# A change to a kernel

A Trainium2 kernel in raw Bass. Each change is traced through the code before it is run; then its result is given, and at the end why.

## The inputs

From the reference program:

~~~python
kernel_name = 'mk_metaformer_d2_conv_nchw256_c907f2'
~~~

The reference program's inputs, by name, type and shape:

~~~text
x: float32 [1, 256, 64, 64]
L0_conv_w_qkv: float32 [768, 256]
L0_conv_w_proj: float32 [256, 256]
L0_conv_temperature: float32 [8, 1, 1]
L0_ffn_router_w: float32 [8, 256]
L0_ffn_w1: float32 [8, 256, 256]
L0_ffn_b1: float32 [8, 256]
L0_ffn_w2: float32 [8, 256, 256]
L0_ffn_b2: float32 [8, 256]
L1_conv_theta_w: float32 [128, 256]
L1_conv_theta_b: float32 [128]
L1_conv_phi_w: float32 [128, 256]
L1_conv_phi_b: float32 [128]
L1_conv_g_w: float32 [128, 256]
L1_conv_g_b: float32 [128]
L1_conv_wz_w: float32 [256, 128]
L1_conv_wz_b: float32 [256]
L1_ffn_Wg: float32 [256, 8]
L1_ffn_bg: float32 [8]
L1_ffn_W1: float32 [8, 256, 1024]
L1_ffn_b1: float32 [8, 1024]
L1_ffn_W2: float32 [8, 1024, 256]
L1_ffn_b2: float32 [8, 256]
~~~

## The kernel

This version passes the check below. Parts that the changes do not touch are left out, as marked.

~~~python
from contextlib import ExitStack
import concourse.bass as bass
from concourse import mybir
F32 = mybir.dt.float32
F16 = mybir.dt.float16
BF16 = mybir.dt.bfloat16
I32 = mybir.dt.int32
ACT = mybir.ActivationFunctionType
ALU = mybir.AluOpType
AX = mybir.AxisListType
ds = bass.ds
P = 128
# ... lines 13 to 15 left out
S = HW * HW
NT = S // P
GT = 4
NG = NT // GT
HEADS = 8
DH = D // HEADS
# ... lines 22 to 42 left out
def semaphore(nc, name):
# ... lines 44 to 62 left out
def make_qkv(nc, x_dram, w_dram, temp_dram, ident32, ident16, xc, wn, tau, qk, vs):
# ... lines 64 to 70 left out
    with ctx:
# ... lines 72 to 280 left out
        def _(pe):
# ... lines 282 to 292 left out
            def project(g):
                for i in range(GT):
                    t = g * GT + i
                    if t >= 2:
                        pe.wait_ge(raw_ready, t - 1)
                    if t >= NV:
                        pe.wait_ge(v_low, t - NV + 1)
                    n = 0
                    for k in range(KB):
                        for xx, ww in ((xh, wh), (xl, wh), (xh, wl)):
                            lhs = tokens(xx, k, t)
                            pe.matmul(pqk[t % 2][:, :], lhs, ww[:, k, 0:QK], start=(n == 0), stop=(n == 5))
                            last = pe.matmul(pv[t % NV][:, 0:D], lhs, ww[:, k, QK:QK + D], start=(n == 0), stop=(n == 5))
                            n += 1
                    last.then_inc(qkv_ready, 1)
# ... lines 308 to 318 left out
            for g in range(NG):
                project(g)
                if g + 2 < NG:
                    turn(g + 2)
def attention(nc, qk, vs, tau, ident16, aout, sorted_rows):
    ctx = ExitStack()
    with ctx:
# ... lines 326 to 383 left out
        def _(pool):
# ... lines 385 to 387 left out
            def divide(c):
                pool.wait_ge(sum_step, c + 1)
                image = aout[:, :, :].rearrange("p k (r h d) -> p (k r) h d", h=HEADS, d=DH)
                pool.tensor_tensor(image[:, ds((c % NCH) * SPT, SPT), ds(c // NCH, 1), :].squeeze(2), osum[:, :, :],
# ... lines 392 to 488 left out
        def _(dve):
# ... lines 490 to 509 left out
            def invert(c):
                dve.wait_ge(out_taken, c + 3)
                dve.reciprocal(rec[:, :], osb[:, :, 2 * DH]).then_inc(rec_ready, 1)
# ... lines 513 to 523 left out
            def step(c, before=True):
                for g in range(NGRP):
                    low(c, g)
                    if before and g == 5:
                        invert(c - 1)
# ... lines 529 to 531 left out
            invert(HEADS * NCH - 1)
# ... lines 533 to 606 left out
def turn_and_split_weights(nc, name, weights, ident32):
    N = len(weights)
    ctx = ExitStack()
    with ctx:
# ... lines 611 to 613 left out
        pt = [ctx.enter_context(nc.psum_tensor(name + f"pt{i}", [P, 512], F32)) for i in range(N)]
# ... lines 615 to 1112 left out
        py = [ps(f"py{u}", [P, 512]) for u in range(2)]
# ... lines 1114 to 1297 left out
def combine_experts(nc, name, tok, weights, y_dram, ident32, out_dram):
# ... lines 1299 to 1302 left out
    with ctx:
        got = [ctx.enter_context(nc.sbuf_tensor(name + f"got{b}", [P, GC, TOP * D], F32)) for b in range(NB)]
        outc = ctx.enter_context(nc.sbuf_tensor(name + "outc", [P, KB, S], F32))
        pt = [ctx.enter_context(nc.psum_tensor(name + f"pt{u}", [P, KB, 256], F32)) for u in range(2)]
        arrived = [semaphore(nc, name + f"arrived{b}") for b in range(NB)]
        added = semaphore(nc, name + "added")
# ... lines 1309 to 1313 left out
        def fetch(eng, q):
            if q >= NB:
                eng.wait_ge(added, TOP * GC * (q - NB + 1))
            eng.dma_start(got[q % NB][:, :, :], src[:, q * GC:(q + 1) * GC, :]).then_inc(arrived[q % NB], 16)
        @block.vector
        def _(dve):
            for t in range(NT):
                if t % GC == 0:
                    dve.wait_ge(arrived[t // GC % NB], 16 * (t // GC // NB + 1))
                for c in range(TOP):
                    if t or c:
                        dve.wait_ge(added, TOP * t + c)
                    dve.scalar_tensor_tensor(out=tok[:, t, :], in0=got[t // GC % NB][:, t % GC, c * D:(c + 1) * D],
                                             scalar=weights[c][:, t:t + 1], in1=tok[:, t, :], op0=ALU.mult,
                                             op1=ALU.add).then_inc(added, 1)
        @block.tensor
        def _(pe):
            for n in range(PAIRS):
                pe.wait_ge(added, 2 * TOP * (n + 1))
# ... lines 1333 to 1376 left out
def layer1_start(nc, tok, shares, y_dram, theta_w, phi_w, g_w, wz_w, tb_dram, pb_dram, gb_dram, zb_dram, ident32, wh, wl,
# ... lines 1378 to 1380 left out
    NPT = 4
# ... lines 1382 to 1384 left out
    with ctx:
# ... lines 1386 to 1416 left out
        added = sem("added")
# ... lines 1418 to 1444 left out
        def _(sp):
            for q in range(NG):
                if q >= NB:
                    sp.wait_ge(added, TOP * GT * (q - NB + 1))
# ... lines 1449 to 1510 left out
        def _(dve):
            def combine(q):
                dve.wait_ge(arrived[q % NB], 16 * (q // NB + 1))
                for c in range(TOP):
                    for i in range(GT):
                        t = q * GT + i
                        if c:
                            dve.wait_ge(added, q * TOP * GT + i + 1)
                        dve.scalar_tensor_tensor(out=tok[:, t, :], in0=got[q % NB][:, i, c * D:(c + 1) * D],
                                                 scalar=shares[c][:, t:t + 1], in1=tok[:, t, :], op0=ALU.mult,
                                                 op1=ALU.add).then_inc(added, 1)
                for i in range(GT):
                    t = q * GT + i
                    dve.wait_ge(added, q * TOP * GT + GT + i + 1)
# ... lines 1525 to 1538 left out
            def lows(q):
                for i in range(GT):
# ... lines 1541 to 1544 left out
                    image = pt[t % NPT][:, :, :].rearrange("p k (r x a) -> p k x r a", r=2, a=2)
                    dve.tensor_reduce(xp[:, :, t * R32:(t + 1) * R32], image, AX.XY, ALU.max).then_inc(pooled, 1)
# ... lines 1547 to 1649 left out
def nonlocal_and_dispatch(nc, qh, ql, kh, kl, gh, gl, zw, zb, prob, pth, ptl, tok, stats, consts, gate_dram, gate_bias_dram,
# ... lines 1651 to 1661 left out
    with ctx:
# ... lines 1663 to 1681 left out
        bias = sb("bias", [P, E_N])
        b1n = sb("b1n", [E_N * NF, P])
        xn = [sb(f"xn{u}", [P, D]) for u in range(NX)]
        xt = [sb(f"xt{u}", [P, 2 * KB, P], F16) for u in range(2)]
        rows = sb("rows", [P, RING, RW])
        halves = rows[:, :, :].bitcast(F16)
        tails = rows[:, :, D:RW]
        val = sb("val", [P, TG, E_N])
        tmp = sb("tmp", [P, TG, E_N])
        hot = sb("hot", [P, TOP, TG, E_N])
        masks = [sb(f"masks{u}", [P, 1 + TG, E_N], F16) for u in range(2)]
        prod = sb("prod", [P, TOP, TG, E_N])
        best = sb("best", [P, TOP, NT])
        gap = sb("gap", [P, NT])
        code = sb("code", [P, TOP, TG])
        place = sb("place", [P, TOP, TG])
        slots = [sb(f"slots{u}", [P, TOP, TG], I32) for u in range(2)]
        cnt = sb("cnt", [P, E_N])
        over = sb("over", [P, E_N, S // ET])
        stops = [sb(f"stops{u}", [P, E_N]) for u in range(2)]
        tiles = sb("tiles", [P, E_N])
        past = sb("past", [P, MAXT, E_N])
        owner = sb("owner", [P, MAXT])
        begin = sb("begin", [P, MAXT])
        score = [ctx.enter_context(nc.psum_tensor(f"nd_score{u}", [P, M_KEYS], F32)) for u in range(2)]
        turned = ctx.enter_context(nc.psum_tensor("nd_turned", [P, M_KEYS], F32))
        both = ps("both")
        small = ps("small")
        outp = both[:, 0:C1]
        proj = both[:, C1:C1 + D]
        px = small[:, 0:2 * KB * P // 2].bitcast(F16).rearrange("p (q c) -> p q c", c=P)
        pl = small[:, 256:256 + TG * E_N].rearrange("p (t e) -> p t e", e=E_N)
        ranks = lambda t: small[:, 288 + t * E_N:288 + TG * E_N].rearrange("p (t e) -> p t e", e=E_N)
        pt = small[:, 320:320 + E_N]
        pb = small[:, 384:384 + E_N * NF]
        s_ready = sem("s_ready")
        max_ready = sem("max_ready")
        exp_ready = sem("exp_ready")
        t_ready = sem("t_ready")
        hi_ready = sem("hi_ready")
        lo_ready = sem("lo_ready")
        o_ready = sem("o_ready")
        rec_ready = sem("rec_ready")
        m3_ready = sem("m3_ready")
        half_ready = sem("half_ready")
        halves_ready = sem("halves_ready")
        z_ready = sem("z_ready")
        added = sem("added")
        counted = sem("counted")
        gathered = sem("gathered")
        scaled = sem("scaled")
        gate_in = sem("gate_in")
        b_in = sem("b_in")
        b_turned = sem("b_turned")
        xn_ready = sem("xn_ready")
        row_high = sem("row_high")
        row_ready = sem("row_ready")
        row_turned = sem("row_turned")
        xt_ready = sem("xt_ready")
        multiplied = sem("multiplied")
        step = sem("step")
        tail_ready = sem("tail_ready")
        ranked = sem("ranked")
        totalled = sem("totalled")
        slots_ready = sem("slots_ready")
        gap_exped = sem("gap_exped")
        sent = [sem(f"sent{i}") for i in range(RING)]
        w1_in = [sem(f"w1_in{j}") for j in range(KB)]
        w1_high = sem("w1_high")
        w1_split = sem("w1_split")
        w2_in = [sem(f"w2_in{j}") for j in range(3)]
        w2_high = sem("w2_high")
        w2_split = sem("w2_split")
        block = ctx.enter_context(nc.Block())
        tiles_of = lambda g: range(g * TG, g * TG + TG)
        in_group = lambda g: slice(g * TG, g * TG + TG)
        TICKS = range(NT + 7)
        due = lambda r, i: (r - i) // TG if (r - i) % TG == 0 and 0 <= (r - i) // TG < NGR else None
        w1_part = lambda r: (r // 4, r // 2 % 2, slice(r % 2 * WF // 2, (r % 2 + 1) * WF // 2))
        scaled_w1 = lambda r: staged[2][:, r % 2 * WF // 2:(r % 2 + 1) * WF // 2]
# ... lines 1762 to 1768 stand in the diff
            with nc.allow_non_contiguous_dma(reason="the gate's few weights"):
                src = gate_dram.rearrange("(k p) e -> p k e", p=P)
                for k in range(KB):
                    sp.dma_start(gate[:, k, :], src[:, k, :]).then_inc(gate_in, 16)
            sp.dma_start(bias[:, :], gate_bias_dram.partition_broadcast(P)).then_inc(gate_in, 16)
            sp.dma_start(b1n[:, :], b1_dram.rearrange("e (n p) -> (e n) p", p=P)).then_inc(b_in, 16)
            for e in range(E_N):
                for j in range(KB):
                    if e:
                        sp.wait_ge(w1_high, 4 * (e - 1) + 2 * j + 2)
                    sp.dma_start(staged[j][:, :], w1_dram[e].rearrange("(k p) f -> p k f", p=P)[:, j, :]
                                 ).then_inc(w1_in[j], 16)
            for i in range(NW2):
                if i < KB:
                    sp.wait_ge(w1_high, 4 * (E_N - 1) + 2 * i + 2)
                elif i == KB:
                    sp.wait_ge(w1_split, NT)
                else:
                    sp.wait_ge(w2_split, i - 2)
                src = w2_dram[i // 2].rearrange("(n p) d -> p n d", p=P)[:, i % 2 * WF // D:(i % 2 + 1) * WF // D, :]
                sp.dma_start(w2_wide(i), src).then_inc(w2_in[i % 3], 16)
        @block.vector
        def _(dve):
            n = 0
            def link(ins):
                nonlocal n
                n += 1
                ins.then_inc(step, 1)
                dve.wait_ge(step, n)
                return n
            def maxima(r):
                dve.wait_ge(s_ready, r + 1)
                dve.tensor_reduce(negmax[r % 4][:, :], score[r % 2][:, :], AX.X, ALU.max, negate=True).then_inc(max_ready, 1)
            def add(r):
                dve.wait_ge(z_ready, r + 1)
                dve.scalar_tensor_tensor(out=tok[:, r, :], in0=proj, scalar=1.0 / W_SCALE, in1=tok[:, r, :], op0=ALU.mult,
                                         op1=ALU.add).then_inc(added, 1)
                dve.wait_ge(added, r + 1)
                dve.bn_stats(stats[:, r, :], tok[:, r, :]).then_inc(counted, 1)
            def gather(r):
                dve.wait_ge(counted, r + 1)
                dve.bn_aggr(mv[:, r, :], stats[:, r, :]).then_inc(gathered, 1)
            def low(r):
                dve.wait_ge(hi_ready, r + 1)
                dve.tensor_tensor(ptl[r % 2], turned[:, :], pth[r % 2], ALU.subtract).then_inc(lo_ready, 1)
            def invert(r):
                dve.wait_ge(exp_ready, r + 1)
                dve.reciprocal(rec[r % 4][:, :], den[r % 4][:, :]).then_inc(rec_ready, 1)
            def scales(g):
                c = in_group(g)
                y, bits = rstd[:, c], rstd[:, c].bitcast(I32)
                dve.wait_ge(gathered, TG * (g + 1))
                link(dve.tensor_scalar(var[:, :], mv[:, c, 1], LN_T_EPS, None, ALU.add))
                link(dve.tensor_scalar(shifted[:, :], var[:, :].bitcast(I32), 1, None, ALU.logical_shift_right))
                link(dve.tensor_scalar(bits, shifted[:, :], -1.0, ROOT_MAGIC, ALU.mult, ALU.add))
                link(dve.tensor_scalar(var[:, :], var[:, :], -0.5, None, ALU.mult))
                for i in range(3):
                    link(dve.tensor_tensor(newton[:, :], y, y, ALU.mult))
                    link(dve.tensor_tensor(newton[:, :], newton[:, :], var[:, :], ALU.mult))
                    link(dve.scalar_tensor_tensor(out=y, in0=newton[:, :], scalar=1.5, in1=y, op0=ALU.add, op1=ALU.mult))
                dve.scalar_tensor_tensor(out=shift[:, c], in0=mv[:, c, 0], scalar=-1.0, in1=y, op0=ALU.mult,
                                         op1=ALU.mult).then_inc(scaled, 1)
            def prepare(t):
                row = halves[:, t % RING, :]
                dve.wait_ge(xn_ready, t + 1)
                if t >= RING:
                    dve.wait_ge(sent[t % RING], 16 * TOP * (t // RING))
                dve.tensor_copy(row[:, 0:D], xn[t % NX][:, :]).then_inc(row_high, 1)
                dve.wait_ge(row_high, t + 1)
                dve.tensor_tensor(row[:, D:2 * D], xn[t % NX][:, :], row[:, 0:D], ALU.subtract).then_inc(row_ready, 1)
            per_tile = lambda x: x.unsqueeze(2).broadcast_to([P, TG, E_N])
            per_expert = lambda x: x[:, :].unsqueeze(1).broadcast_to([P, TG, E_N])
            def choose(i, g):
                link(dve.tensor_reduce(best[:, i, in_group(g)], val[:, :, :], AX.X, ALU.max))
                link(dve.tensor_tensor(tmp[:, :, :], val[:, :, :], per_tile(best[:, i, in_group(g)]), ALU.is_equal))
                link(dve.tensor_tensor(tmp[:, :, :], tmp[:, :, :], per_expert(first), ALU.mult))
                marks[g, "code", i] = link(dve.tensor_reduce(code[:, i, :], tmp[:, :, :], AX.X, ALU.max))
                link(dve.tensor_tensor(hot[:, i, :, :], per_expert(first), per_tile(code[:, i, :]), ALU.is_equal))
            def first_choice(g):
                dve.wait_ge(multiplied, TG * (g + 1))
                if g:
                    dve.wait_ge(tail_ready, g)
                marks[g, "taken"] = link(dve.tensor_tensor(val[:, :, :], pl, per_expert(bias), ALU.add))
                choose(0, g)
            def second_choice(g):
                link(dve.scalar_tensor_tensor(out=val[:, :, :], in0=hot[:, 0, :, :], scalar=-BIG, in1=val[:, :, :],
                                              op0=ALU.mult, op1=ALU.add))
                choose(1, g)
                marks[g, "mask"] = link(dve.tensor_tensor(masks[g % 2][:, 1:1 + TG, :], hot[:, 0, :, :], hot[:, 1, :, :],
                                                          ALU.add))
                with nc.allow_low_precision(reason="counts of at most one for each tile"):
                    marks[g, "seen"] = link(dve.tensor_reduce(masks[(g + 1) % 2][:, 0, :], masks[g % 2][:, :, :]
                                                              .rearrange("p t e -> p e t"), AX.X, ALU.add))
            def places(g):
                dve.wait_ge(ranked, g + 1)
                marks[g, "ranked"] = link(dve.tensor_tensor(
                    prod[:, :, :, :], ranks(0).unsqueeze(1).broadcast_to([P, TOP, TG, E_N]), hot[:, :, :, :], ALU.mult))
                link(dve.tensor_reduce(place[:, :, :], prod[:, :, :, :], AX.X, ALU.add))
                if g >= 2:
                    for t in tiles_of(g - 2):
                        dve.wait_ge(sent[t % RING], 16 * TOP * (t // RING + 1))
                dve.tensor_copy(slots[g % 2][:, :, :], place[:, :, :]).then_inc(slots_ready, 1)
            def tables():
                dve.wait_ge(totalled, 1)
                link(dve.tensor_copy(cnt[:, :], pt))
                OV = [P, E_N, S // ET]
                link(dve.tensor_tensor(over[:, :, :], cnt[:, :].unsqueeze(2).broadcast_to(OV),
                                       steps[:, :].unsqueeze(1).broadcast_to(OV), ALU.is_gt))
                link(dve.tensor_reduce(tiles[:, :], over[:, :, :], AX.X, ALU.add))
                link(dve.tensor_copy(stops[0][:, :], tiles[:, :]))
                b, d = 0, 1
                while d < E_N:
                    dve.tensor_copy(stops[1 - b][:, 0:d], stops[b][:, 0:d])
                    link(dve.tensor_tensor(stops[1 - b][:, d:E_N], stops[b][:, d:E_N], stops[b][:, 0:E_N - d], ALU.add))
                    b, d = 1 - b, 2 * d
                OW = [P, MAXT, E_N]
                link(dve.tensor_tensor(past[:, :, :], tile_no[:, :].unsqueeze(2).broadcast_to(OW),
                                       stops[b][:, :].unsqueeze(1).broadcast_to(OW), ALU.is_ge))
                link(dve.tensor_reduce(owner[:, :], past[:, :, :], AX.X, ALU.add))
                link(dve.tensor_tensor(past[:, :, :], past[:, :, :], tiles[:, :].unsqueeze(1).broadcast_to(OW), ALU.mult))
                link(dve.tensor_reduce(begin[:, :], past[:, :, :], AX.X, ALU.add))
                dve.tensor_scalar(tile_expert[:, :], owner[:, :], float(E_N - 1), None, ALU.min)
                dve.tensor_scalar(tile_code[:, :], owner[:, :], -1.0, float(E_N), ALU.mult, ALU.add)
                link(dve.tensor_tensor(begin[:, :], tile_no[:, :], begin[:, :], ALU.subtract))
                link(dve.tensor_scalar(begin[:, :], begin[:, :], float(ET), None, ALU.mult))
                link(dve.scalar_tensor_tensor(out=begin[:, :], in0=owner[:, :], scalar=float(REGION), in1=begin[:, :],
                                              op0=ALU.mult, op1=ALU.add))
                link(dve.tensor_scalar(tile_row[:, :], begin[:, :], float(E_N * REGION), None, ALU.min))
            def shares():
                w = [x[:, :] for x in weights]
                dve.wait_ge(gap_exped, 1)
                link(dve.tensor_scalar(w[0], gap[:, :], 1.0, None, ALU.add))
                link(dve.reciprocal(w[0], w[0]))
                link(dve.tensor_tensor(w[1], w[0], gap[:, :], ALU.mult))
            def w2_low(i):
                dve.wait_ge(w2_high, i + 1)
                dve.scalar_tensor_tensor(out=w2_to(1, i), in0=w2_wide(i), scalar=W_SCALE, in1=w2_to(0, i), op0=ALU.mult,
                                         op1=ALU.subtract).then_inc(w2_split, 1)
            link(dve.memset(masks[0][:, 0, :], 0.0))
            maxima(0)
            maxima(1)
            low(0)
            invert(0)
            maxima(2)
            low(1)
            dve.wait_ge(gate_in, 16 * (KB + 1))
            link(dve.tensor_scalar(gate[:, :, :], gate[:, :, :], W_SCALE, None, ALU.mult))
            link(dve.tensor_scalar(bias[:, :], bias[:, :], W_SCALE, None, ALU.mult))
            link(dve.tensor_copy(gates[:, 0, :, :], gate[:, :, :]))
            marks["gates"] = link(dve.tensor_tensor(gates[:, 1, :, :], gate[:, :, :], gates[:, 0, :, :], ALU.subtract))
            dve.wait_ge(b_turned, 1)
            marks["b1"] = link(dve.tensor_copy(b1t[:, :, :], pb.rearrange("p (e n) -> p e n", n=NF)))
# ... lines 1921 to 1928 stand in the diff
                g = due(r, 6)
                if g is not None:
                    prepare(TG * g)
                g = due(r, 7)
                if g is not None:
                    prepare(TG * g + 2)
                    prepare(TG * g + 3)
# ... lines 1936 to 1947 stand in the diff
                g = due(r, 6)
                if g is not None:
                    prepare(TG * g + 1)
                g = due(r, 9)
                if g is not None:
                    second_choice(g)
                for i in range(w2_before(r - 1), w2_before(r)):
                    w2_low(i)
            marks["gap"] = link(dve.tensor_tensor(gap[:, :], best[:, 1, :], best[:, 0, :], ALU.subtract))
            tables()
            shares()
            dve.wait_ge(w2_split, NW2)
        @block.scalar
        def _(act):
            def exps(r):
                act.wait_ge(max_ready, r + 1)
                if r >= 2:
                    act.wait_ge(t_ready, r - 1)
                if r >= 4:
                    act.wait_ge(m3_ready, r - 3)
                act.activation(prob[r % 2], score[r % 2][:, :], ACT.Exp, bias=negmax[r % 4][:, 0:1],
                               accum_out=den[r % 4][:, 0:1]).then_inc(exp_ready, 1)
            def high(r):
                act.wait_ge(t_ready, r + 1)
                if r >= 2:
                    act.wait_ge(o_ready, r - 1)
                act.activation(pth[r % 2], turned[:, :], ACT.Copy).then_inc(hi_ready, 1)
            def image(r):
                act.wait_ge(o_ready, r + 1)
                act.wait_ge(rec_ready, r + 1)
                if r >= 2:
                    act.wait_ge(halves_ready, r - 1)
                act.activation(m3[r % 2][:, :], outp, ACT.Copy, scale=rec[r % 4][:, 0:1]).then_inc(m3_ready, 1)
            def w1_to_high(r):
                e, j, c = w1_part(r)
                act.wait_ge(w1_in[j], 16 * e + 16)
                if r >= 2:
                    act.wait_ge(w1_split, r - 1)
                act.activation(scaled_w1(r), staged[j][:, c], ACT.Copy, scale=W_SCALE)
                act.activation(w1[:, e, 0, j, c], staged[j][:, c], ACT.Copy, scale=W_SCALE).then_inc(w1_high, 1)
            def w2_to_high(i):
                act.wait_ge(w2_in[i % 3], 16 * (i // 3 + 1))
                act.wait_ge(z_ready, NT)
                act.activation(w2_to(0, i), w2_wide(i), ACT.Copy, scale=W_SCALE).then_inc(w2_high, 1)
            def normed(t):
                act.wait_ge(scaled, t // TG + 1)
                if t >= NX:
                    act.wait_ge(row_ready, t - NX + 1)
                act.activation(xn[t % NX][:, :], tok[:, t, :], ACT.Identity, bias=shift[:, t:t + 1],
                               scale=rstd[:, t:t + 1]).then_inc(xn_ready, 1)
            def take(t):
                act.wait_ge(row_turned, t + 1)
                act.activation(xt[t % 2][:, :, :], px, ACT.Copy).then_inc(xt_ready, 1)
            def tail(g):
                s0 = g * TG % RING
                act.wait_ge(step, marks[g, "code", 0])
                act.wait_ge(row_ready, TG * (g + 1))
                act.activation(tails[:, s0:s0 + TG, 0], code[:, 0, :], ACT.Copy)
                act.activation(tails[:, s0:s0 + TG, 1:1 + NR], tok2[:, in_group(g)].unsqueeze(2).broadcast_to([P, TG, NR]),
                               ACT.Copy).then_inc(tail_ready, 1)
            exps(0)
            exps(1)
# ... lines 2010 to 2018 stand in the diff
                    take(TG * g + 1)
                g = due(r, 8)
                if g is not None:
                    take(TG * g + 3)
                if r + 2 < NT:
                    high(r + 2)
                g = due(r, 7)
                if g is not None:
# ... lines 2027 to 2032 stand in the diff
                    normed(TG * g + 1)
                g = due(r, 6)
                if g is not None:
                    normed(TG * g + 2)
                    normed(TG * g + 3)
                g = due(r, 9)
                if g is not None:
                    tail(g)
                if r < NT:
                    w1_to_high(r)
                for i in range(w2_before(r - 1), w2_before(r)):
                    w2_to_high(i)
            act.wait_ge(step, marks["gap"])
            act.activation(gap[:, :], gap[:, :], ACT.Exp, scale=1.0 / W_SCALE).then_inc(gap_exped, 1)
        @block.tensor
        def _(pe):
            def scores(r):
                if r >= 2:
                    pe.wait_ge(exp_ready, r - 1)
                of_row = lambda x: x[:, :].rearrange("p (i r) -> p r i", r=R1)[:, r, :]
                rh, rl = of_row(qh), of_row(ql)
                for m in range(2):
                    c = slice(m * 512, (m + 1) * 512)
                    to = score[r % 2][:, c]
                    pe.matmul(to, rh, kh[:, c], start=True, stop=False)
                    pe.matmul(to, rh, kl[:, c], start=False, stop=False)
                    last = pe.matmul(to, rl, kh[:, c], start=False, stop=True)
                last.then_inc(s_ready, 1)
            def turn(r):
                pe.wait_ge(exp_ready, r + 1)
                if r:
                    pe.wait_ge(lo_ready, r)
                for m in range(MT):
                    c = slice(m * P, (m + 1) * P)
                    last = pe.transpose(turned[:, c], prob[r % 2][:, c], ident32[:, :])
                last.then_inc(t_ready, 1)
# ... lines 2069 to 2075 stand in the diff
                    pe.matmul(outp, pth[r % 2][:, c], gl[:, m, :], start=False, stop=False)
                    last = pe.matmul(outp, ptl[r % 2][:, c], gh[:, m, :], start=False, stop=(m == MT - 1))
# ... lines 2078 to 2083 stand in the diff
                pe.matmul(proj, ones[0:1, :], zb[0], start=False, stop=False)
                pe.matmul(proj, ones[0:1, :], zb[1], start=False, stop=True).then_inc(z_ready, 1)
            def turn_row(t):
                pe.wait_ge(row_ready, t + 1)
                if t % TG == 0 and t:
                    pe.wait_ge(step, marks[t // TG - 1, "ranked"])
                for q in range(2 * KB):
                    last = pe.transpose(px[:, q, :], halves[:, t % RING, q * P:(q + 1) * P], ident16[:, :])
                last.then_inc(row_turned, 1)
            def mult(t):
                pe.wait_ge(xt_ready, t + 1)
                k8 = 0
                for q in range(2 * KB):
                    for w in range(2):
                        last = pe.matmul(pl[:, t % TG, :], xt[t % 2][:, q, :], gates[:, w, q % KB, :], start=(k8 == 0),
                                         stop=(k8 == 4 * KB - 1), skip_group_check=True)
                        k8 += 1
                last.then_inc(multiplied, 1)
            def rank(g):
                pe.wait_ge(step, marks[g, "mask"])
                every = lambda x, k: x.unsqueeze(1).broadcast_to([P, k, E_N])
                mask = masks[g % 2]
                pe.matmul(ranks(0), below[:, :], mask[:, 1:1 + TG, :], start=True, stop=False, skip_group_check=True)
                for t in range(TG):
                    pe.matmul(ranks(t), ones[:, :], every(mask[:, t, :], TG - t), start=False, stop=False,
                              skip_group_check=True)
                pe.matmul(ranks(0), ones[:, :], every(base[:, :], TG), start=False, stop=True, skip_group_check=True
                          ).then_inc(ranked, 1)
            scores(0)
            scores(1)
            pe.wait_ge(b_in, 16)
            pe.transpose(pb, b1n[:, :], ident32[0:E_N * NF, 0:E_N * NF]).then_inc(b_turned, 1)
            turn(0)
            scores(2)
            turn(1)
            times_g(0)
            pe.wait_ge(step, marks["b1"])
            for r in TICKS:
                if r + LOOKED < NT:
                    scores(r + LOOKED)
                g = due(r, 10)
                if g is not None:
                    rank(g)
                g = due(r, 7)
                if g is not None:
                    mult(TG * g)
                    turn_row(TG * g + 1)
# ... lines 2131 to 2138 stand in the diff
                if g is not None:
                    mult(TG * g + 1)
                    turn_row(TG * g + 2)
                if r + 1 < NT:
                    times_g(r + 1)
                g = due(r, 7)
                if g is not None:
                    mult(TG * g + 2)
                    turn_row(TG * g + 3)
                g = due(r, 6)
                if g is not None:
                    turn_row(TG * g)
            pe.wait_ge(step, marks[NGR - 1, "ranked"])
            pe.matmul(pt, ones[:, :], masks[NGR % 2][:, 0, :], start=True, stop=True, skip_group_check=True
                      ).then_inc(totalled, 1)
        @block.gpsimd
        def _(pool):
            def split(r):
                pool.wait_ge(m3_ready, r + 1)
                if r >= 2:
                    pool.wait_ge(z_ready, r - 1)
                pool.tensor_copy(m3h[r % 2][:, :], m3[r % 2][:, :]).then_inc(half_ready, 1)
                pool.wait_ge(half_ready, r + 1)
                pool.tensor_tensor(m3l[r % 2][:, :], m3[r % 2][:, :], m3h[r % 2][:, :], ALU.subtract).then_inc(halves_ready, 1)
            def w1_low(r):
                e, j, c = w1_part(r)
                pool.wait_ge(w1_high, r + 1)
                pool.tensor_tensor(w1[:, e, 1, j, c], scaled_w1(r), w1[:, e, 0, j, c], ALU.subtract).then_inc(w1_split, 1)
            def send(t):
                g = t // TG
                if t % TG == 0:
                    pool.wait_ge(slots_ready, g + 1)
                    pool.wait_ge(tail_ready, g + 1)
                for i in range(TOP):
                    to = bass.IndirectOffsetOnAxis(ap=slots[g % 2][:, i, t % TG:t % TG + 1], axis=0)
                    pool.indirect_dma_start(out=sorted_dram, out_offset=to, in_=rows[:, t % RING, :], in_offset=None
                                            ).then_inc(sent[t % RING], 16)
# ... lines 2176 to 2186 stand in the diff
                     gate_dram, gate_bias_dram, w1_dram, b1_dram, w2_dram, w1, w2, b1t, tile_expert, tile_row, tile_code,
                     sorted_dram, ident32, ident16):
    F = 4 * D
    half = room[:, :].bitcast(F16)
    at = 0
    def part(n, b=None):
        nonlocal at
        x = half[:, at:at + n]
        at += n
        return x if b is None else x.rearrange("p (a b) -> p a b", b=b)
    wh, wl = part(4 * D, D), part(4 * D, D)
    qh, ql = part(S), part(S)
    kh, kl = part(M_KEYS), part(M_KEYS)
    gh, gl = part(MT * C1, C1), part(MT * C1, C1)
    NBIAS = 3 * C1 + D
    bh, bl = part(NBIAS)[0:1, :], part(NBIAS)[0:1, :]
    GOT = GT * TOP * D
    behind = room[:, at // 2:E_N * F // P * D]
    got = [behind[:, i * GOT:(i + 1) * GOT].rearrange("p (t c) -> p t c", c=TOP * D) for i in range(3)]
    layer1_start(nc, tok, shares, y_dram, theta_w, phi_w, g_w, wz_w, theta_b, phi_b, g_b, wz_b, ident32, wh, wl, bh, bl,
                 qh, ql, kh, kl, gh, gl, got)
    prob = [behind[:, u * M_KEYS:(u + 1) * M_KEYS] for u in range(2)]
    at += 4 * M_KEYS
    pth = [part(M_KEYS) for u in range(2)]
    ptl = [part(M_KEYS) for u in range(2)]
    zb = [x[0:1, 3 * C1:NBIAS] for x in (bh, bl)]
    nonlocal_and_dispatch(nc, qh, ql, kh, kl, gh, gl, (wh[:, 3, :], wl[:, 3, :]), zb, prob, pth, ptl, tok, stats, consts,
                          gate_dram, gate_bias_dram, w1_dram, b1_dram, w2_dram, w1, w2, b1t, shares, tile_expert, tile_row,
                          tile_code, sorted_dram, ident32, ident16)
def build(nc, x, w_qkv, w_proj, temperature, router_w, w1_0, b1_0, w2_0, b2_0, theta_w, theta_b, phi_w, phi_b,
          g_w, g_b, wz_w, wz_b, gate_w, gate_b, w1_1, b1_1, w2_1, b2_1, out):
    IN_USE.clear()
    sorted_rows = [nc.dram_tensor(f"sorted_rows{i}", (SROWS, RW), F32, kind="Internal").ap() for i in range(2)]
    y_dram = nc.dram_tensor("expert_rows", (YROWS, D), F32, kind="Internal").ap()
    ctx = ExitStack()
    with ctx:
        sb = lambda name, shape, dt: ctx.enter_context(nc.sbuf_tensor(name, shape, dt))
        ident32 = sb("ident32", [P, P], F32)
        ident16 = sb("ident16", [P, P], F16)
        below = sb("below", [P, P], F16)
        ones = sb("ones", [P, P], F16)
        steps = sb("steps", [P, S // ET], F32)
        first = sb("first", [P, E_N], F32)
        stats = sb("stats", [P, NT, 6], F32)
        tile_no = sb("tile_no", [P, MAXT], F32)
        tok2 = sb("tok2", [P, NT], F32)
        base = sb("base", [P, E_N], F16)
        consts = (below, ones, steps, first, tile_no, tok2, base)
        make_identities(nc, ident32, ident16)
        make_routing_constants(nc, *consts)
        tok = sb("tok", [P, NT, D], F32)
        image = tok[:, :, :].rearrange("p t c -> p (t c)").rearrange("p (k s) -> p k s", k=KB)
        with ExitStack() as c2:
            sb2 = lambda name, shape, dt: c2.enter_context(nc.sbuf_tensor(name, shape, dt))
            tau = sb2("tau", [P, HEADS], F32)
            qk = sb2("qk", [P, NT, HEADS, 4 * DH], F16)
            vs = sb2("vs", [P, NT, HEADS, VW], F16)
            flat = qk[:, :, :, :].rearrange("p t h c -> p (t h c)").bitcast(F32)
            WN = 3 * D // P * D
            wn = flat[:, NT * HEADS * 2 * DH - WN:NT * HEADS * 2 * DH].rearrange("p (m c) -> p m c", c=D)
            make_qkv(nc, x, w_qkv, temperature, ident32, ident16, image, wn, tau, qk, vs)
            attention(nc, qk, vs, tau, ident16, image, sorted_rows)
        project_attention(nc, x, w_proj, image, ident32, tok, stats)
        shares = [sb(f"share{i}", [P, NT], F32) for i in range(TOP)]
        moe(nc, "m0", tok, shares, D, True, router_w, True, None, w1_0, b1_0, w2_0, b2_0, sorted_rows[0], y_dram, ident16,
            ident32, consts, True, stats, None)
        clear_semaphores(nc)
        F = 4 * D
        with ExitStack() as c2:
            sb2 = lambda name, shape, dt: c2.enter_context(nc.sbuf_tensor("m1" + name, shape, dt))
            tile_expert = sb2("tile_expert", [P, MAXT], I32)
            tile_row = sb2("tile_row", [P, MAXT], I32)
            tile_code = sb2("tile_code", [P, MAXT], F32)
            b1t = sb2("b1t", [P, E_N, F // P], F32)
            w1 = sb2("w1", [P, E_N, 2, KB, F], F16)
            room = sb2("room", [P, E_N * F // P * D], F32)
            w2 = room[:, :].bitcast(F16).rearrange("p (h e n d) -> p h e n d", h=2, e=E_N, d=D)
            layer1_attention(nc, tok, shares, y_dram, stats, theta_w, theta_b, phi_w, phi_b, g_w, g_b, wz_w, wz_b, room,
                             consts, gate_w, gate_b, w1_1, b1_1, w2_1, w1, w2, b1t, tile_expert, tile_row, tile_code,
                             sorted_rows[1], ident32, ident16)
# ... lines 2267 to 2291 left out
~~~

## The check

Each version is built for the chip and then run in the instruction-level simulator with its race detector on. The run must end, and the outputs must be finite and agree with the reference within bounds. A version can fail by a data race, a semaphore race, a deadlock, NaN or inf, wrong values, a read of memory that it has not written, or a refusal by the build. The simulator fills memory that was never written with NaN and refuses most reads of bytes that still belong to an earlier tile. The race detector takes semaphore waits and drains, with what follows from them, as order. Queue order serves between TensorE's matmuls and transposes, except in the row-tile case below; on another engine it does not order a compute instruction's write after an earlier compute instruction's read, whatever the distance. It also counts as data races, when nothing orders them, two engines on one PSUM bank and 32-partition quadrant, reads included; two matmuls from different row tiles of one tiling mode into one bank and quadrant; and two Pool instructions in which different Q7 cores both read or both write the same 16 partitions, the cores being counted from each operand's start partition. A wait on an engine's compute instruction covers its earlier compute instructions. Most reads of SBUF or PSUM bytes last written under another tensor's name are refused, padding included.

## Change 1, to the kernel above

~~~diff
--- before.py
+++ after.py
@@ -1762,7 +1762,7 @@
         NW2 = E_N * NF * D // WF
         w2_wide = lambda i: staged[i % 3][:, :].rearrange("p (n d) -> p n d", d=D)
         w2_to = lambda h, i: w2[:, h, i // 2, i % 2 * WF // D:(i % 2 + 1) * WF // D, :]
-        w2_before = lambda r: min(NW2, max(0, r - NT)) if r < NT + 6 else NW2
+        w2_before = lambda r: min(NW2, max(0, 3 * (r - NT))) if r < NT + 6 else NW2
         marks = {}
         @block.sync
         def _(sp):
@@ -1921,8 +1921,10 @@
             for r in TICKS:
                 if r + LOOKED < NT:
                     maxima(r + LOOKED)
-                if r < NT:
-                    add(r)
+                if 1 <= r <= NT:
+                    add(r - 1)
+                if r + 1 < NT:
+                    invert(r + 1)
                 g = due(r, 10)
                 if g is not None:
                     places(g)
@@ -1936,12 +1938,10 @@
                 g = due(r, 8)
                 if g is not None:
                     first_choice(g)
-                if r < NT:
-                    gather(r)
+                if 1 <= r <= NT:
+                    gather(r - 1)
                 if r + 2 < NT:
                     low(r + 2)
-                if r + 1 < NT:
-                    invert(r + 1)
                 g = due(r, 4)
                 if g is not None:
                     scales(g)
@@ -2010,9 +2010,8 @@
             high(0)
             exps(2)
             high(1)
+            image(0)
             for r in TICKS:
-                if r < NT:
-                    image(r)
                 g = due(r, 7)
                 if g is not None:
                     take(TG * g)
@@ -2027,6 +2026,8 @@
                     take(TG * g + 2)
                 if r + LOOKED < NT:
                     exps(r + LOOKED)
+                if r + 1 < NT:
+                    image(r + 1)
                 g = due(r, 5)
                 if g is not None:
                     normed(TG * g)
@@ -2069,7 +2070,9 @@
             def times_g(r):
                 pe.wait_ge(lo_ready, r + 1)
                 if r:
-                    pe.wait_ge(added, r)
+                    pe.wait_ge(m3_ready, r)
+                if r >= 2:
+                    pe.wait_ge(added, r - 1)
                 for m in range(MT):
                     c = slice(m * P, (m + 1) * P)
                     pe.matmul(outp, pth[r % 2][:, c], gh[:, m, :], start=(m == 0), stop=False)
@@ -2078,6 +2081,7 @@
                 last.then_inc(o_ready, 1)
             def project(r):
                 pe.wait_ge(halves_ready, r + 1)
+                pe.wait_ge(m3_ready, min(r + 2, NT))
                 pe.matmul(proj, m3h[r % 2][:, :], zw[0], start=True, stop=False)
                 pe.matmul(proj, m3h[r % 2][:, :], zw[1], start=False, stop=False)
                 pe.matmul(proj, m3l[r % 2][:, :], zw[0], start=False, stop=False)
@@ -2131,8 +2135,8 @@
                 g = due(r, 8)
                 if g is not None:
                     mult(TG * g + 3)
-                if r < NT:
-                    project(r)
+                if 1 <= r <= NT:
+                    project(r - 1)
                 if r + 2 < NT:
                     turn(r + 2)
                 g = due(r, 7)
@@ -2176,11 +2180,11 @@
             for r in range(NT + 11):
                 if r < NT:
                     split(r)
+                if 1 <= r <= NT:
+                    w1_low(r - 1)
                 t = r - 11
                 if t >= 0:
                     send(t)
-                if r < NT:
-                    w1_low(r)
             for s in range(RING):
                 pool.wait_ge(sent[s], 16 * TOP * len(range(s, NT, RING)))
 def layer1_attention(nc, tok, shares, y_dram, stats, theta_w, theta_b, phi_w, phi_b, g_w, g_b, wz_w, wz_b, room, consts,
~~~

### Trace

**Step 1. The hunks in order.**
- `w2_before` grows by three per tick after NT; it touches `staged`, `w2`, `w2_high`, `w2_split`.
- DVE: `add(r - 1)` replaces `add(r)`, and `invert(r + 1)` moves up; bank `both`, `tok`, `rec`, `den`.
- DVE: `gather(r - 1)` replaces `gather(r)`; `mv`, `gathered`.
- ACT: `image(0)` joins the prelude; `image(r)` leaves the head of the tick.
- ACT: `image(r + 1)` now follows `exps(r + LOOKED)`; `outp`, `m3`, `m3_ready`.
- PE `times_g`: the wait on `added` r becomes `m3_ready` r plus `added` r-1.
- PE `project`: new wait `m3_ready, min(r + 2, NT)`.
- PE loop: `project(r - 1)` for 1..NT.
- Pool: `w1_low(r - 1)`, placed before `send`.

**Step 2. Constants.** `w1_part(r)` gives e = r // 4, and SP waits for `w1_split` NT as the full count, so NT = 4·E_N. The offsets +1, +2, +3 inside a group and `multiplied, TG * (g + 1)` give TG = 4. The prelude runs `scores(2)`, `maxima(2)` and `exps(2)`, so LOOKED is taken as 3; its line is left out.

**Step 3. Bank `both`, steady state.** `outp` and `proj` share it, so PE, ACT and DVE must take strict turns. The PSUM page of the Trainium skill says that two engines on one bank and quadrant collide even on disjoint columns.
- PE at tick r: `project(r-1)`, then `times_g(r+1)`.
- `project(r-1)` waits `m3_ready` r+1, so `image(r)` has finished reading.
- `add(r-1)` waits `z_ready` r, so it follows that project.
- `times_g(r+1)` waits `m3_ready` r+1 and `added` r, so `add(r-1)` has finished.
- `image(r+1)` waits `o_ready` r+2, so it follows `times_g(r+1)`.

The chain is image(r), project(r-1), add(r-1), times_g(r+1), image(r+1): one access at a time.

**Step 4. First trips.** `times_g(0)`, then `image(0)` with `o_ready` 1. At tick 0 `times_g(1)` waits `m3_ready` 1; no project has run, so no `added` wait is due. At tick 1 `project(0)` waits `m3_ready` 2 (`image(1)`), `add(0)` follows, and `times_g(2)` waits `added` 1. These trips are serialized.

**Step 5. Last trips.** At tick NT-1, `times_g(NT)` does not exist, so its `added` wait is gone. What then orders `project(NT-1)` at tick NT after `add(NT-2)`, which reads `proj` at DVE tick NT-1?
- `halves_ready` NT comes from `split(NT-1)`, which waits only `z_ready` NT-2.
- `m3_ready` NT comes from `image(NT-1)`, behind `times_g(NT-1)`, which waits only `added` NT-2, that is `add(NT-3)`.

Neither covers `add(NT-2)`; the direct waits leave a hole.

**Step 6. Other PE waits between those two projects.** At r = NT-1, `due(r, 7)` is (NT-8)/4, a whole number, so g = NT/4 - 2. After `project(NT-2)`, PE runs `mult(TG * g + 1)` and `turn_row(TG * g + 2)`. The latter has `pe.wait_ge(row_ready, t + 1)`. That count is reached by `prepare(TG * g + 2)`, which DVE runs at the same tick under `due(r, 7)`, below `add(r - 1)`. In `add`, `dve.wait_ge(added, r + 1)` stands before `bn_stats`, so DVE has waited for `add(NT-2)` to complete before issuing that prepare. The path add(NT-2) → row_ready → turn_row → project(NT-1) therefore exists on every schedule. For NT = 32 it is tick 31, g = 6, row 26. The hole is closed by the routing work.

**Step 7. Accumulation bits.** `times_g(r+1)` with start at m = 0 clears the bits of the whole bank. `project(r-1)` has already issued its stop and its data has been read. Conversely, `project(r-1)` starts after the `times_g(r)` group is complete, and clearing bits leaves data. No open group is damaged.

**Step 8. `rec` and `den`.** `invert(r+1)` writes `rec[(r+1) % 4]`, last read by `image(r-3)`. It waits `exp_ready` r+2, and `exps(r+1)` had waited `m3_ready` r-2, which is that image. For r = 3, `invert(4)` waits for `exps(4)`, which waited `m3_ready` 1. `exps(r+3)` writes `den` after `m3_ready` r, `image(r-1)`; that image waited for its invert through `rec_ready`. Both are ordered.

**Step 9. `m3`, `m3h`, `m3l`.** `image(r+1)` waits `halves_ready` r, so `split(r-1)` has read the slot. `split(r+1)` waits `z_ready` r, so `project(r-1)` has read both halves. The later project is covered because its wait names the index and not the tick.

**Step 10. A cycle at a middle tick r?** 
- PE: `scores(r+3)` needs exps(r+1); `project(r-1)` needs image(r) and split(r-1), from tick r-1; `turn(r+2)` needs exps(r+2) and low(r+1); `times_g(r+1)` needs add(r-1).
- DVE: `maxima(r+3)` needs scores(r+3); `add(r-1)` needs the project.
- ACT: `high(r+2)` needs turn(r+2); `exps(r+3)` needs maxima(r+3); `image(r+1)` needs times_g(r+1), invert(r+1) and halves_ready r.
- Pool: `split(r)` needs image(r) and project(r-2).

Every arrow points backward. On a routing tick r = 4g+7, `take(4g+2)` precedes `image(r+1)`; its `turn_row(4g+2)` precedes `times_g(r+1)` on PE, and its row comes from a prepare that needs only `add(r-1)`. No loop forms.

**Step 11. `gather` and `scales`.** At r = 4g+4 DVE runs `gather(4g+3)` and only then `scales(g)`, which waits `gathered` 4g+4. The last group is at r = NT, where `gather(NT-1)` still runs. The count just suffices.

**Step 12. Bank `small`.** `first_choice`, `rank`, `places` and the next group's `turn_row` are tied by `multiplied`, the `mask` mark, `ranked` and the `ranked` mark; none moved.

**Step 13. `w1_low` and sends.** At `w1_to_high(r)` the wait is `w1_split` r-1, `w1_low(r-2)`, now at Pool tick r-1, whose split needs `image(r-1)`. That is available. `w1_low(NT-1)` runs at Pool tick NT, so SP's wait for `w1_split` NT ends.

**Step 14. `w2`.** At tick NT+1, `w2_to_high(0..2)` waits `z_ready` NT, the last read of the aliased `room` parts; earlier `ptl` and `prob` work lies behind it. At NT+2, loads 3..5 wait `w2_split` 1..3, from DVE tick NT+1. Three staging slots and three parts per tick fit. With E_N = 8 and WF = 4·D, 16 parts leave one for tick NT+6.

**Step 15. Weighing.** No fault survives. The riskiest access is `project(NT-1)` writing the bank that `add(NT-2)` reads; it is closed by `pe.wait_ge(row_ready, t + 1)` in `turn_row` at tick NT-1. The forecast is a pass, with left-out lines and that indirect ordering as the remaining risk.

Verdict before the run: it passes the check (chance of passing: 86 in 100).

### Result

The version passed the check. It also gave the right result on a Trainium2 chip.

## Why change 1 passed

A near version failed with a data race:

~~~text
PsumBankConflict: PSUM bank conflict (core 0): PE WRITE(nd_both) and the earlier Activation READ(nd_both) both use PSUM bank 6, partitions 0-31, and nothing orders them: the earlier instruction is Activation instruction #1812 and engine PE is only synchronized with Activation instructions through #1811.
Prior Instruction I-11976 : ACT Activation wait:S[nd_rec_ready]>=1 out=[dt.float32@nd_m30_set:[[128, 128], [1, 128]]] in=[dt.float32@nd_both_set:[[512, 128], [1, 128]], 0, dt.float32@nd_rec0_set:[[1, 128], [1, 1]], 0] func=ActivationFunctionType.Copy  update:S[nd_m3_ready]++1
[cut]
~~~

From that version to this one:

~~~diff
--- before.py
+++ after.py
@@ -2070,4 +2070,6 @@
             def times_g(r):
                 pe.wait_ge(lo_ready, r + 1)
+                if r:
+                    pe.wait_ge(m3_ready, r)
                 if r >= 2:
                     pe.wait_ge(added, r - 1)
~~~

The bank could most easily have broken on the first trip. `outp` and `proj` are both slices of `both`, so PE must not write there while ACT reads. The deciding rule stands on the PSUM skill page and in the message: two engines on one bank and quadrant collide.

For r >= 2, `times_g(r)` waits `added` r-1, that is `add(r-2)`. That add follows `project(r-2)`, which waits `m3_ready` r, so `image(r-1)` is already covered. At r = 1 no `added` wait exists and no project has run. `lo_ready` 2 leads through `low(1)` only to `high(1)`, the ACT instruction just before `image(0)`. Only `pe.wait_ge(m3_ready, r)` orders `image(0)` before `times_g(1)`.

The near version lacked that wait. Its message names an ACT read of `nd_both` that writes `nd_m30` after `nd_rec_ready` >= 1: `image(0)`, #1812. PE was synchronized only through #1811, likely `high(1)`. The PE write is not named; likely it is the first matmul of `times_g(1)`.

At the tail, `project(NT-1)` follows `add(NT-2)` through `row_ready` in `turn_row`, as the code shows.

The trace in hindsight. The forecast was right. Step 4 decided it: `times_g(1)` waits `m3_ready` 1 with no project before it, exactly where the near version failed. It did not say that from r = 2 on the `added` wait alone suffices.

Step 10 is false in "a prepare that needs only `add(r-1)`": `prepare(t)` also waits `xn_ready` t + 1, and `sent` once t >= RING. `normed(4g+2)` runs an ACT tick earlier, so that arrow still points backward; the `sent` arrow rests on RING, which is left out.

Step 5 is too narrow in its two "waits only": `split(NT-1)` also waits `m3_ready` NT, and `times_g(NT-1)` also waits `lo_ready` NT and `m3_ready` NT-1. None of these covers `add(NT-2)`, so its hole stands. Step 6 recounts correctly: at NT = 32, tick 31, g = 6, row 26. Step 2's LOOKED and step 14's sizes rested on left-out lines. The pass settles the doubts about a cycle and about the tail ordering for the simulator.

To carry over. When two engines take turns on a PSUM bank and a wait is replaced by a chain through later work, run the first trips by hand: guarded waits may not yet exist there, and another wait that covers the reader, direct or through a chain, or a drain with what follows from it, must then carry the order.
